# A change to a kernel

A Trainium2 kernel in raw Bass. Each change is traced through the code before it is run; then its result is given, and at the end why.

## The inputs

From the reference program:

~~~python
kernel_name = 'mk_sandwich_d2_jaxref_r8_494bf6'
~~~

The reference program's inputs, by name, type and shape:

~~~text
L0_attn_video: float32 [8, 512, 128]
L0_attn_Wq: float32 [128, 128]
L0_attn_bq: float32 [128]
L0_attn_Wk: float32 [128, 128]
L0_attn_bk: float32 [128]
L0_attn_Wv: float32 [128, 128]
L0_attn_bv: float32 [128]
L0_attn_Wo: float32 [128, 128]
L0_attn_bo: float32 [128]
L0_attn_proj: float32 [32, 8]
L0_attn_W1: float32 [512, 128]
L0_attn_b1: float32 [512]
L0_attn_W2: float32 [128, 512]
L0_attn_b2: float32 [128]
L0_attn_g2: float32 [128]
L0_attn_be2: float32 [128]
L0_attn_g3: float32 [128]
L0_attn_be3: float32 [128]
L0_ffn_in_proj_w: float32 [384, 128]
L0_ffn_in_proj_b: float32 [384]
L0_ffn_out_proj_w: float32 [128, 128]
L0_ffn_out_proj_b: float32 [128]
L0_ffn_gate_w: float32 [8, 128]
L0_ffn_gate_b: float32 [8]
L0_ffn_expert_w: float32 [8, 128, 128]
L0_ffn_expert_b: float32 [8, 128]
L0_ffn_ln1_w: float32 [128]
L0_ffn_ln1_b: float32 [128]
L0_ffn_ln2_w: float32 [128]
L0_ffn_ln2_b: float32 [128]
L1_attn_Wq: float32 [128, 128]
L1_attn_Wk: float32 [128, 128]
L1_attn_Wv: float32 [128, 128]
L1_attn_Wo: float32 [128, 128]
L1_attn_We: float32 [16, 128]
L1_ffn_gate_W: float32 [8, 128]
L1_ffn_w1_e: float32 [8, 128, 512]
L1_ffn_w3_e: float32 [8, 128, 512]
L1_ffn_w2_e: float32 [8, 512, 128]
L1_ffn_w1_s: float32 [8, 128, 64]
L1_ffn_w3_s: float32 [8, 128, 64]
L1_ffn_w2_s: float32 [8, 64, 128]
~~~

## The kernel

This version passes the check below. Parts that the changes do not touch are left out, as marked.

~~~python
from contextlib import ExitStack
import concourse.bass as bass
from concourse import mybir
F32 = mybir.dt.float32
F32R = mybir.dt.float32r
BF16 = mybir.dt.bfloat16
I32, U32 = mybir.dt.int32, mybir.dt.uint32
ALU = mybir.AluOpType
ACT = mybir.ActivationFunctionType
AXX = mybir.AxisListType.X
RMAX = bass.bass_isa.ReduceOp.max
B, S, D = 8, 512, 128
P = 128
T = S // P
H, DH = 16, 8
# ... lines 16 to 18 left out
NE = 8
LANES = 2
WIDE = 4
EPS = 1e-5
EPS_K = 1e-4
SCALE = DH ** -0.5
PADS = (NE * B * S + S) // S
class Chain:
    def __init__(self, eng, sem, per, passed):
        self.eng, self.sem, self.per, self.passed = eng, sem, per, passed
        self.b, self.n, self.base = 0, 0, 0
    def start(self, b, base=0):
        self.b, self.n, self.base = b, 0, base
    def do(self, ins):
        self.n += 1
        return ins.then_inc(self.sem, 1)
    def sync(self, but=0):
        self.eng.wait_ge(self.sem, self.b * self.per + (self.base + self.n - but))
    def end(self):
        assert self.n == self.per, f"the chain signals {self.n} times an iteration"
def bc(ap, n):
    return ap.unsqueeze(1).broadcast_to([ap.shape[0], n, ap.shape[1]])
def each(ap, n):
    return ap.unsqueeze(len(ap.shape)).broadcast_to(list(ap.shape) + [n])
def ln_stats(nc, ch, src, stats, mv):
    for t in range(T):
        ch.do(nc.vector.bn_stats(stats[:, t, :], src[:, t, :]))
    ch.sync()
    ch.eng.sem_inc(ch.passed, 1)
    for t in range(T):
        ch.do(nc.vector.bn_aggr(mv[:, t, :], stats[:, t, :]))
    ch.sync()
    return nc.vector.tensor_scalar_add(mv[:, :, 1], mv[:, :, 1], EPS)
def wide_stats(nc, ch, src, stats, mv):
    n = len(src)
    for L in range(n + 1):
# ... lines 55 to 64 left out
def ln_apply(nc, ch, dst, src, mv, rstd):
    for t in range(T):
        ch.do(nc.vector.tensor_scalar(dst[:, t, :], src[:, t, :], mv[:, t, 0:1], rstd[:, t:t + 1],
                                      ALU.subtract, ALU.mult))
# ... lines 69 to 77 left out
        def _(pool):
            numbers = sorted(sem.num for sem in sems)
            start = 0
            for n in range(1, len(numbers) + 1):
                if n == len(numbers) or numbers[n] != numbers[n - 1] + 1:
                    pool.sem_clear(range(numbers[start], numbers[n - 1] + 1))
                    start = n
def performer_layer(nc, X, ident, w, consts, padded):
    ctx = ExitStack()
    with ctx:
        sems = []
        def sem(name):
            sems.append(ctx.enter_context(nc.semaphore("pf_" + name)))
            return sems[-1]
        sb = lambda name, shape, dt=F32: ctx.enter_context(nc.sbuf_tensor("pf_" + name, shape, dt))
        sb2 = lambda name, shape, dt=F32: [sb(f"{name}{L}", shape, dt) for L in range(LANES)]
        sem2 = lambda name: [sem(f"{name}{L}") for L in range(LANES)]
# ... lines 95 to 105 left out
        ones = sb("ones", [P, 32])
        half = sb("half", [P, T])
        stats, mv, rstd = sb2("stats", [P, T, 6]), sb2("mv", [P, T, 2]), sb2("rstd", [P, T])
        y, yb, yT = sb2("y", [P, T, D]), sb2("yb", [P, T, D]), sb2("yT", [P, S])
# ... lines 110 to 121 left out
        loaded, projected, init, half_ready = sem("loaded"), sem("projected"), sem("init"), sem("half_ready")
        passed = sem("passed")
        var_ready, rstd_ready = sem2("var_ready"), sem2("rstd_ready")
        y_ready, yb_ready, yT_ps, yT_ready = sem2("y_ready"), sem2("yb_ready"), sem2("yT_ps"), sem2("yT_ready")
# ... lines 126 to 135 left out
        dve_steps, r_ready = sem2("dve_steps"), sem2("r_ready")
        PER = 4 * 3 * T - 1 + 2 * 2 + 6
        first_loads = [(wq, w["WqT"]), (wk, w["WkT"]), (wv, w["WvT"]), (bq, w["bq"]), (bk, w["bk"]),
                       (hsel, consts["hsel"]), (bv, w["bv"])]
        loads = [(bo, w["bo"]), (bmask, consts["bmask"]), (wo, w["WoT"]), (g2, w["g2"]), (be2, w["be2"]),
                 (w1, w["W1T"]), (b1, w["b1"]), (w2, w["W2T"]), (b2, w["b2"]), (g3, w["g3"]), (be3, w["be3"])]
        lanes = range(LANES)
# ... lines 143 to 152 left out
        block = ctx.enter_context(nc.Block())
# ... lines 154 to 172 left out
            def rsqrt(L, norm):
                pool.wait_ge(var_ready[L], norm + 1)
                nc.gpsimd.tensor_tensor(rstd[L][:], mv[L][:, :, 1], half[:], ALU.pow).then_inc(rstd_ready[L], 1)
# ... lines 176 to 210 left out
            def moments(L, src):
                ln_stats(nc, ch[L], src, stats[L], mv[L]).then_inc(var_ready[L], 1)
# ... lines 213 to 235 left out
                def affine(L, tile, gain, shift):
                    ch[L].do(nc.vector.tensor_tensor(tile[:], tile[:], bc(gain[:], T), ALU.mult))
                    ch[L].sync()
                    return nc.vector.tensor_tensor(tile[:], tile[:], bc(shift[:], T), ALU.add)
# ... lines 240 to 491 left out
GH = 4
NG = H // GH
CE = D // 8
HIGH, LOW = (1, 2), (0, 3)
def attention_layer(nc, X, Y, ident, w, consts, causal):
    layer = "rope_" if causal else "ctx_"
    halves = nc.dram_tensor(layer + "halves", [B, 6, D, S], F32, kind="Internal").ap()
    contexts = None if causal else nc.dram_tensor(layer + "contexts", [B, 6, CE, S], F32, kind="Internal").ap()
    guards = nc.dram_tensor(layer + "guards", [NG, P, 32], F32, kind="Internal").ap()
    KS = 96
# ... lines 502 to 508 left out
    if causal:
        STATS, AGGR, EPS_STEP, OFFSETS, NORM = 0, 1, 2, 4, 5
        AT = {"yT": 8, "rT": 12, "q": 14, "k": 15, "v": 17, "o0": 2, "o1": 10, "oT": 18, "wo": 22}
    else:
        STATS, AGGR, EPS_STEP, OFFSETS, NORM = 0, 1, 2, 4, 5
        AT = {"yT": 8, "q": 12, "k": 13, "c": 15, "v": 18, "o0": 2, "o1": 10, "oT": 17, "wo": 21}
    TURN = 6
    STATS2 = 23
    AGGR2, EPS2, OFFSETS2, NORM2 = STATS2 + 1, STATS2 + 2, STATS2 + 4, STATS2 + 6
    ctx = ExitStack()
    with ctx:
        sb = lambda name, shape, dt=F32: ctx.enter_context(nc.sbuf_tensor(layer + name, shape, dt))
        sems = []
        def sem(name):
            sems.append(ctx.enter_context(nc.semaphore(layer + name)))
            return sems[-1]
# ... lines 525 to 548 left out
        loads = [(wq, w["WqT"]), (wk, w["WkT"]), (wv, w["WvT"])]
        out_loads = [(wo, w["WoT"])]
        yT, qk, qk4 = sb("yT", [P, S]), sb("qk", [P, 2, S]), sb("qk4", [P, 4, S], F32R)
        stats, mv, rstd, nb = sb("stats", [P, T, 6]), sb("mv", [P, B, T, 2]), sb("rstd", [P, B, T]), sb("nb", [P, B, T])
        half = sb("half", [P, T])
# ... lines 554 to 559 left out
            turned, rot, rT, yb = sb("turned", [P, T, D]), sb("rot", [P, T, D]), sb("rT", [P, S]), sb("yb", [P, T, D])
            tokens = lambda c: Y[:, c * T:(c + 1) * T, :]
        else:
            we, cc, c4, y = sb("we", [P, CE]), sb("cc", [CE, 2, S]), sb("c4", [CE, 4, S], F32R), sb("y", [P, T, D])
# ... lines 564 to 567 left out
        stats2, mv2, rstd2, nb2 = sb("stats2", [P, T, 6]), sb("mv2", [P, T, 2]), sb("rstd2", [P, T]), sb("nb2", [P, T])
        loaded, out_loaded, k_clear, half_ready = sem("loaded"), sem("out_loaded"), sem("k_clear"), sem("half_ready")
# ... lines 570 to 575 left out
        dve_steps, pool_steps = sem("dve_steps"), sem("pool_steps")
        var_ready, rstd_ready, nb_ready, y_ready, turned_ready, rot_ready = sem("var_ready"), sem("rstd_ready"), sem("nb_ready"), sem("y_ready"), sem("turned_ready"), sem("rot_ready")
        yT_ps, yT_ready, rT_ps, rT_ready = sem("yT_ps"), sem("yT_ready"), sem("rT_ps"), sem("rT_ready")
# ... lines 579 to 582 left out
        var2_ready, rstd2_ready, nb2_ready, z_ready, done = sem("var2_ready"), sem("rstd2_ready"), sem("nb2_ready"), sem("z_ready"), sem("done")
        def group(b, g):
            return b + g // NG, g % NG
        within = lambda b: 0 <= b < B
        tile = lambda ap, t: ap[:, t * P:(t + 1) * P]
        by_token = lambda bank: bank[:].rearrange("p (t d) -> p t d", t=T)
        rounds = range(-2, B + 1)
        ring, side = [], []
# ... lines 591 to 601 left out
        def bank(name, b, k=0):
            return side_bank[0] if SIDE and name != "s" else s_bank[spot[name, b, k] % SR]
        ctx.callback(clear, nc, sems)
        block = ctx.enter_context(nc.Block())
# ... lines 606 to 672 left out
            def inverse_root(c):
                pool.wait_ge(var_ready, c + 1)
                nc.gpsimd.tensor_tensor(rstd[:, c], mv[:, c, :, 1], half[:], ALU.pow).then_inc(rstd_ready, 1)
            def inverse_root2(a):
                pool.wait_ge(var2_ready, a + 1)
                nc.gpsimd.tensor_tensor(rstd2[:], mv2[:, :, 1], half[:], ALU.pow).then_inc(rstd2_ready, 1)
# ... lines 679 to 805 left out
            def offsets(c):
                dve.wait_ge(rstd_ready, c + 1)
                nc.vector.scalar_tensor_tensor(nb[:, c], mv[:, c, :, 0], -1.0, rstd[:, c], ALU.mult, ALU.mult).then_inc(nb_ready, 1)
# ... lines 809 to 857 left out
            def offsets2(a):
                dve.wait_ge(rstd2_ready, a + 1)
                nc.vector.scalar_tensor_tensor(nb2[:], mv2[:, :, 0], -1.0, rstd2[:], ALU.mult, ALU.mult).then_inc(nb2_ready, 1)
# ... lines 861 to 928 left out
            def normalise(c):
                act.wait_ge(nb_ready, c + 1)
                if c and not causal:
                    act.wait_ge(yT_ps, c)
                for t in range(T):
                    last = nc.scalar.activation(tokens(c)[:, t, :], X[:, c * T + t, :], ACT.Identity, scale=rstd[:, c, t:t + 1],
                                                bias=nb[:, c, t:t + 1])
                last.then_inc(y_ready, 1)
            def keep_turned(c):
                act.wait_ge(yT_ps, c + 1)
                nc.scalar.activation(yT[:], bank("yT", c)[:], ACT.Copy).then_inc(yT_ready, 1)
# ... lines 940 to 963 left out
            def exponentials(b, n, u):
                if n % GH == 0 and u == 0 and b * NG + n // GH >= 2:
                    act.wait_ge(pv_done, (b * NG + n // GH - 1) * T)
                act.wait_ge(st_ready, (b * H + n) * 2 + u + 1)
                nc.scalar.activation(probs[n // GH % 2][:, n % GH, u * units[0]:u * units[0] + units[u]],
                                     st_bank[u][:, 0:units[u]], ACT.Exp, scale=SCALE if causal else 1.0).then_inc(p_ready, 1)
# ... lines 970 to 985 left out
            def normalise2(a):
                act.wait_ge(nb2_ready, a + 1)
                if a:
                    act.wait_ge(done, a)
                for t in range(T):
                    last = nc.scalar.activation(z[:, t, :], r[:, t, :], ACT.Identity, scale=rstd2[:, t:t + 1], bias=nb2[:, t:t + 1])
                last.then_inc(z_ready, 1)
# ... lines 993 to 1059 left out
                    last = nc.tensor.transpose(tile(bank("yT", c), t), tokens(c)[:, t, :], ident[:])
# ... lines 1061 to 1194 left out
    left = probs if k == 0 else tmp
# ... lines 1196 to 1213 left out
def gate_tokens(nc, SRC, ident, w, consts, GATES, prefix, experts=None, halves=None, values=None):
    ctx = ExitStack()
    with ctx:
        sb = lambda name, shape, dt=F32: ctx.enter_context(nc.sbuf_tensor(prefix + name, shape, dt))
        sems = []
        lanes = range(WIDE)
        IT = B // WIDE
        def sem(name):
            sems.append(ctx.enter_context(nc.semaphore(prefix + name)))
            return sems[-1]
        sb2 = lambda name, shape, dt=F32: [sb(f"{name}{L}", shape, dt) for L in lanes]
        sem2 = lambda name: [sem(f"{name}{L}") for L in lanes]
        y_bank = [ctx.enter_context(nc.psum_tensor(f"{prefix}y_bank{L}", [P, 512], F32)) for L in lanes]
        small = [ctx.enter_context(nc.psum_tensor(f"{prefix}small{L}", [P, 512], F32)) for L in lanes]
        gw, order = sb("gw", [P, NE]), sb("order", [P, NE])
        loads = [(gw, w["gateT"]), (order, consts["order"])]
        FIRST = 2
        if halves is None:
            gb, eb = sb("gb", [P, NE]), sb("eb", [NE, D])
# ... lines 1233 to 1238 left out
        stats, mv, rstd = sb2("stats", [P, T, 6]), sb2("mv", [P, T, 2]), sb2("rstd", [P, T])
        half = sb("half", [P, T])
        if halves is None:
            lg, tmp = sb("lg", [P, B * T, NE]), sb("tmp", [P, B * T, NE])
            hot, red = sb("hot", [P, 2, B * T, NE]), sb("red", [P, B * T, 2])
        loaded, half_ready, passed, dve_steps = sem("loaded"), sem("half_ready"), sem("passed"), sem("dve_steps")
        staged = [sem(f"staged{k}") for k in range(2)]
        high_ready, low_ready = sem("high_ready"), sem("low_ready")
        var_ready, rstd_ready, y_ready = sem2("var_ready"), sem2("rstd_ready"), sem2("y_ready")
        yT_ps, yf_ready, yT_kept, gate_ps = sem2("yT_ps"), sem2("yf_ready"), sem2("yT_kept"), sem2("gate_ps")
        lg_ready, e_ready, gates_ready = sem("lg_ready"), sem("e_ready"), sem("gates_ready")
        gl_ready, gT_ps, gT_ready, bias_ps, biased = sem2("gl_ready"), sem2("gT_ps"), sem2("gT_ready"), sem2("bias_ps"), sem2("biased")
        PER = (WIDE * (3 * T - 1) + WIDE if halves else 0) + WIDE
        ctx.callback(clear, nc, sems)
        block = ctx.enter_context(nc.Block())
        @block.sync
        def _(sp):
            for dst, src in loads:
                sp.dma_start(dst[:], src).then_inc(loaded, 16)
            def stage_in(e, k):
                sp.dma_start(stage[k][:, 0, :], w["w1"][e]).then_inc(staged[k], 16)
                sp.dma_start(stage[k][:, 1, :], w["w3"][e]).then_inc(staged[k], 16)
                sp.dma_start(stage[k][:, 2, :], w["w2"][e].rearrange("p c d -> p (c d)")).then_inc(staged[k], 16)
            if halves:
                for e in range(FIRST):
                    stage_in(e, e)
        @block.gpsimd
        def _(pool):
            nc.gpsimd.memset(half[:], -0.5).then_inc(half_ready, 1)
            pool.wait_ge(half_ready, 1)
            if halves:
                with pool.Fori(0, IT) as i:
                    for L in lanes:
                        pool.wait_ge(var_ready[L], i + 1)
                        nc.gpsimd.tensor_tensor(rstd[L][:], mv[L][:, :, 1], half[:], ALU.pow).then_inc(rstd_ready[L], 1)
# ... lines 1274 to 1294 left out
        def _(dve):
            ch = Chain(dve, dve_steps, PER, passed)
            with dve.Fori(0, IT) as i:
                ch.start(i)
                tiles = [bass.ds((i * WIDE + L) * T, T) for L in lanes]
                if halves:
                    for L, last in enumerate(wide_stats(nc, ch, [SRC[:, tiles[L], :] for L in lanes], stats, mv)):
                        last.then_inc(var_ready[L], 1)
                    for L in lanes:
                        x = SRC[:, tiles[L], :]
                        dve.wait_ge(rstd_ready[L], i + 1)
# ... lines 1306 to 1310 left out
                        last.then_inc(y_ready[L], 1)
# ... lines 1312 to 1315 left out
                else:
                    for L in lanes:
                        nc.vector.tensor_copy(y[L][:], SRC[:, tiles[L], :]).then_inc(y_ready[L], 1)
                dve.wait_ge(loaded, 16 * len(loads))
                for L in lanes:
                    dve.wait_ge(gate_ps[L], i + 1)
                    logits = small[L][:, 0:T * NE].rearrange("p (t e) -> p t e", e=NE)
# ... lines 1323 to 1328 left out
            if halves:
                for e in range(FIRST):
                    dve.wait_ge(high_ready, e + 1)
                    nc.vector.tensor_tensor(low[:, e], stage[e][:], high[:, e].bitcast(F32), ALU.subtract).then_inc(low_ready, 1)
            else:
                ch.start(0, IT * PER)
                ch.sync()
                shift_logits(nc, ch, lg, red).then_inc(lg_ready, 1)
# ... lines 1337 to 1340 left out
                keep_chosen(nc, ch, lg, hot, GATES).then_inc(gates_ready, 1)
                dve.wait_ge(gates_ready, 1)
                with dve.Fori(0, IT) as i:
                    for L in lanes:
                        nc.vector.tensor_copy(gl[L][:], GATES[:, bass.ds((i * WIDE + L) * T, T), :]).then_inc(gl_ready[L], 1)
                    for L in lanes:
                        own = SRC[:, bass.ds((i * WIDE + L) * T, T), :]
                        dve.wait_ge(bias_ps[L], i + 1)
                        nc.vector.tensor_tensor(own, y_bank[L][:].rearrange("p (t d) -> p t d", t=T), own, ALU.add).then_inc(biased[L], 1)
        @block.tensor
        def _(pe):
            with pe.Fori(0, IT) as i:
                for L in lanes:
                    pe.wait_ge(y_ready[L], i + 1)
# ... lines 1355 to 1357 left out
                pe.wait_ge(loaded, 16 * len(loads))
# ... lines 1359 to 1366 left out
            if not halves:
                pe.wait_ge(lg_ready, 1)
                with pe.Fori(0, IT) as i:
                    for L in lanes:
                        pe.wait_ge(gl_ready[L], i + 1)
                        for t in range(T):
                            last = nc.tensor.transpose(small[L][0:NE, t * P:(t + 1) * P], gl[L][:, t, :], ident[:])
                        last.then_inc(gT_ps[L], 1)
                    for L in lanes:
                        pe.wait_ge(gT_ready[L], i + 1)
                        for t in range(T):
                            last = nc.tensor.matmul(y_bank[L][:, t * P:(t + 1) * P], gT[L][:, t * P:(t + 1) * P], eb[:],
                                                    start=True, stop=True)
# ... lines 1380 to 1512 stand in the diff
    G, GN = 2, B * T // 2
    DX = D + 2
    XR, YR, RING, LAG, WR = 5, 3, 4, 3, 3
    TILES = [("shared", b) for b in range(FRONT)] + [("routed", j) for j in range(NT)] + [("shared", b) for b in range(FRONT, B)]
    N = len(TILES)
    LOADS = [None] + list(range(NT)) + ([None] if FRONT < B else [])
    uses = [0 if k == "shared" and n < FRONT else n + 1 if k == "routed" else NT + 1 for k, n in TILES]
    last_use = {s: max(i for i in range(N) if uses[i] == s) for s in range(len(LOADS))}
    routed_before = lambda i: sum(1 for k, _ in TILES[:i] if k == "routed")
    M = N * FC
    ctx = ExitStack()
    with ctx:
        sems = []
        def sem(name):
            sems.append(ctx.enter_context(nc.semaphore("sw_" + name)))
            return sems[-1]
        sb = lambda name, shape, dt=F32: ctx.enter_context(nc.sbuf_tensor("sw_" + name, shape, dt))
        ps = lambda name: ctx.enter_context(nc.psum_tensor("sw_" + name, [P, 512], F32))
        xs, ys = consts["xs"], nc.dram_tensor("sw_ys", [2 * B * S, D], F32, kind="Internal").ap()
# ... lines 1532 to 1534 left out
        logits = d_bank
        gw, order, tables, marks = sb("gw", [P, NE]), sb("order", [P, NE]), sb("tables", [P, 3, P]), sb("marks", [P, NE + 64 + NT + NE])
        upper, before, same, ones = (sb(n, [P, P], BF16) for n in ("upper", "before", "same", "ones"))
        ids, half = sb("ids", [P, B * T, 2]), sb("half", [P, T])
        YT, rows = sb("YT", [P, B * S]), sb("rows", [P, B * T, 2, DX])
        lg, tmp = sb("lg", [P, B * T, NE]), sb("tmp", [P, B * T, NE])
        hot, red = sb("hot", [P, 2, B * T, NE]), sb("red", [P, B * T, 2])
# ... lines 1542 to 1555 left out
        chosen = [rows[:, b * T:(b + 1) * T, :, 0:D] for b in range(B)]
        stats, mv, rstd, nb = sb("stats", [P, 2, T, 6]), sb("mv", [P, 2 * B, T, 2]), sb("rstd", [P, 2 * B, T]), sb("nb", [P, 2 * B, T])
        first_loaded, tables_loaded, ids_loaded, half_ready = sem("first_loaded"), sem("tables_loaded"), sem("ids_loaded"), sem("half_ready")
        tables_ready, ones_ready, ids_ready = sem("tables_ready"), sem("ones_ready"), sem("ids_ready")
        dve_steps, passed = sem("dve_steps"), sem("passed")
        var_ready, rstd_ready, nb_ready, y_ready, copied = sem("var_ready"), sem("rstd_ready"), sem("nb_ready"), sem("y_ready"), sem("copied")
        flip_ps, yT_ready, logit_ps = sem("flip_ps"), sem("yT_ready"), sem("logit_ps")
# ... lines 1563 to 1570 left out
        halfway, added, z_ready, done, out_stored = sem("halfway"), sem("added"), sem("z_ready"), sem("done"), sem("out_stored")
# ... lines 1572 to 1581 left out
        block = ctx.enter_context(nc.Block())
        @block.sync
        def _(sp):
# ... lines 1585 to 1620 left out
            def turn(b):
                pe.wait_ge(y_ready, b + 1)
                if b >= 4:
                    pe.wait_ge(yT_ready, b - 3)
                for t in range(T):
                    last = nc.tensor.transpose(tile(flips[b % 4], t), rows[:, b * T + t, 0, 0:D], ident[:])
                last.then_inc(flip_ps, 1)
# ... lines 1628 to 1717 left out
            def normalise(b):
                act.wait_ge(nb_ready, b + 1)
                for t in range(T):
                    last = nc.scalar.activation(rows[:, b * T + t, 0, 0:D], X[:, b * T + t, :], ACT.Identity, scale=rstd[:, b, t:t + 1],
                                                bias=nb[:, b, t:t + 1])
                last.then_inc(y_ready, 1)
# ... lines 1724 to 1805 left out
            def rsqrt(n):
                pool.wait_ge(var_ready, n + 1)
                nc.gpsimd.tensor_tensor(rstd[:, n], mv[:, n, :, 1], half[:], ALU.pow).then_inc(rstd_ready, 1)
# ... lines 1809 to 1860 left out
        def _(dve):
            ch = Chain(dve, dve_steps, 0, passed)
            ch.start(0)
            def moments(n, src):
                for t in range(T):
                    last = nc.vector.bn_stats(stats[:, n % 2, t, :], src[:, t, :])
                ch.do(last)
                ch.sync()
                for t in range(T):
                    last = nc.vector.bn_aggr(mv[:, n, t, :], stats[:, n % 2, t, :])
                ch.do(last)
                ch.sync()
                nc.vector.tensor_scalar_add(mv[:, n, :, 1], mv[:, n, :, 1], EPS).then_inc(var_ready, 1)
            def offsets(n):
                dve.wait_ge(rstd_ready, n + 1)
                nc.vector.scalar_tensor_tensor(nb[:, n], mv[:, n, :, 0], -1.0, rstd[:, n], ALU.mult, ALU.mult).then_inc(nb_ready, 1)
# ... lines 1877 to 1976 left out
            def second_sum(b):
                dve.wait_ge(halfway, b + 1)
                pair = chosen[b]
                nc.vector.tensor_tensor(pair[:, :, 0, :], pair[:, :, 0, :], pair[:, :, 1, :], ALU.add).then_inc(added, 1)
                dve.wait_ge(added, b + 1)
            def residual(b):
                dve.wait_ge(z_ready, b + 1)
                x = X[:, b * T:(b + 1) * T, :]
                nc.vector.tensor_tensor(x, x, chosen[b][:, :, 1, :], ALU.add).then_inc(done, 1)
            moments(0, X[:, 0:T, :])
            for b in range(B):
# ... lines 1988 to 1993 left out
                if b == 1:
                    dve.wait_ge(tables_loaded, 16 * len(table_loads))
                    for k, dst in enumerate((upper, before, same)):
                        nc.vector.tensor_copy(dst[:], tables[:, k, :]).then_inc(tables_ready, 1)
# ... lines 1998 to 2036 left out
def build(nc, dram, out):
    ctx = ExitStack()
    with ctx:
        X = ctx.enter_context(nc.sbuf_tensor("X", [P, B * T, D], F32))
        ident = ctx.enter_context(nc.sbuf_tensor("ident", [P, P], F32))
        x_loaded, padded = ctx.enter_context(nc.semaphore("x_loaded")), ctx.enter_context(nc.semaphore("padded"))
        consts = dict(dram, xs=nc.dram_tensor("sw_xs", [PADS * S, D + 2], F32, kind="Internal").ap())
        first = slice(0, LANES * T)
        x_dram = dram["video"].rearrange("b (t p) d -> p (b t) d", p=P)
        with nc.Block() as block:
            @block.sync
            def _(sp):
                sp.dma_start(ident[:], dram["ident"]).then_inc(x_loaded, 16)
                sp.dma_start(X[:, first, :], x_dram[:, first, :]).then_inc(x_loaded, 16)
# ... lines 2051 to 2059 stand in the diff
    import numpy as np
    i = {k: np.asarray(v) for k, v in i.items()}
    con = np.ascontiguousarray
    rows = lambda a: con(np.broadcast_to(a.reshape(1, -1), (P, a.size)))
    col = lambda a: con(a.reshape(-1, P).T)
    chunks = lambda a: con(a.reshape(-1, P, a.shape[-1]).transpose(1, 0, 2))
    d = {"video": i["L0_attn_video"]}
    p = "L0_attn_"
    for n in ("Wq", "Wk", "Wv", "Wo", "W1"):
# ... lines 2069 to 2073 left out
    for n in ("bv", "bo", "b2", "g2", "be2", "g3", "be3"):
        d[p + n] = rows(i[p + n])
    p = "L0_ffn_"
    order = np.arange(D).reshape(H, DH).T.reshape(-1)
    for n, k in (("q", 0), ("k", 1), ("v", 2)):
        own = k * D + (np.arange(D) if n == "v" else order)
        d[p + "W" + n + "T"] = con(i[p + "in_proj_w"][own].T)
        d[p + "b" + n] = (rows if n == "v" else col)(i[p + "in_proj_b"][own])
# ... lines 2082 to 2088 stand in the diff
    for n in ("Wq", "Wk", "Wv", "Wo", "We"):
        d[p + n + "T"] = con((i[p + n][order] if n in ("Wq", "Wk") else i[p + n]).T)
    p = "L1_ffn_"
    d[p + "gateT"] = con(i[p + "gate_W"].T)
    parts = [np.concatenate([i[p + n + "_e"], i[p + n + "_s"].transpose(1, 0, 2).reshape(1, D, F)]) for n in ("w1", "w3")]
    parts.append(np.concatenate([i[p + "w2_e"], i[p + "w2_s"].reshape(1, F, D)]).reshape(NE + 1, FC, P, D).transpose(0, 2, 1, 3).reshape(NE + 1, P, F))
    d[p + "all"] = con(np.stack(parts, axis=2))
    f = np.float32
# ... lines 2097 to 2119 left out
def kernel(**inputs):
# ... lines 2121 to 2125 left out
    dram = {k: nc.dram_tensor("in_" + k, a.shape, mybir.dt.from_np(a.dtype), kind="ExternalInput").ap()
# ... lines 2127 to 2131 left out
~~~

## The check

Each version is built for the chip and then run in the instruction-level simulator with its race detector on. The run must end, and the outputs must be finite and agree with the reference within bounds. A version can fail by a data race, a semaphore race, a deadlock, NaN or inf, wrong values, a read of memory that it has not written, or a refusal by the build. The simulator fills memory that was never written with NaN and refuses most reads of bytes that still belong to an earlier tile.

## Change 1, to the kernel above

~~~diff
--- before.py
+++ after.py
@@ -1380,133 +1380,347 @@
                         last.then_inc(bias_ps[L], 1)
                     for L in lanes:
                         pe.wait_ge(biased[L], i + 1)
-def mixture_layer(nc, X, Y, ident, w, consts):
+def mixture_weights(nc, ctx, w, consts):
+    sb = lambda name, shape: ctx.enter_context(nc.sbuf_tensor("mo_" + name, shape, F32))
+    loaded = ctx.enter_context(nc.semaphore("mo_loaded"))
+    we, gw, gb, order, gain, shift = sb("we", [P, NE * D]), sb("gw", [P, NE]), sb("gb", [P, NE]), sb("order", [P, NE]), sb("gain", [P, D]), sb("shift", [P, D])
+    loads = [(we, w["expertT"]), (gw, w["gateT"]), (gb, w["gate_b"]), (order, consts["order"]), (gain, w["ln2_w"]), (shift, w["ln2_b"])]
+    with nc.Block() as block:
+        @block.sync
+        def _(sp):
+            for dst, src in loads:
+                sp.dma_start(dst[:], src).then_inc(loaded, 16)
+    return we, gw, gb, order, gain, shift, loaded, len(loads)
+def mixture_layer(nc, X, Y, ident, weights, w, consts):
+    DX = 5
+    AX = NE - DX
+    GB = 2
+    GT = GB * T
+    SLOTS = T * DX
+    BANKS = 3
+    STATS, AGGR, EPS_SLOT, OFFSETS = 10, 12, 14, 19
+    STATS2, AGGR2, EPS2, OFFSETS2, RESIDUAL = 15, 17, 19, 2, 18
+    LOGITS, GATES = 14, 3
+    we, gw, gb, order, gain, shift, mix_loaded, n_loads = weights
     ctx = ExitStack()
     with ctx:
-        gates = ctx.enter_context(nc.sbuf_tensor("mo_gates", [P, B * T, NE], F32))
-        YT = ctx.enter_context(nc.sbuf_tensor("mo_YT", [P, B * S], F32))
-        gate_tokens(nc, Y, ident, w, consts, gates, "mg_", values=YT)
+        sb = lambda name, shape, dt=F32: ctx.enter_context(nc.sbuf_tensor("mo_" + name, shape, dt))
         sems = []
         def sem(name):
             sems.append(ctx.enter_context(nc.semaphore("mo_" + name)))
             return sems[-1]
-        lanes = range(LANES)
-        sb = lambda name, shape, dt=F32: ctx.enter_context(nc.sbuf_tensor("mo_" + name, shape, dt))
-        sb2 = lambda name, shape, dt=F32: [sb(f"{name}{L}", shape, dt) for L in lanes]
-        sem2 = lambda name: [sem(f"{name}{L}") for L in lanes]
-        pb = [[ctx.enter_context(nc.psum_tensor(f"mo_pb{L}{i}", [P, 1024], F32)) for i in range(2)] for L in lanes]
-        we, gain, shift = sb("we", [P, NE * D]), sb("gain", [P, D]), sb("shift", [P, D])
-        loads = [(gain, w["ln2_w"]), (shift, w["ln2_b"])]
-        yT, g = sb2("yT", [P, S]), sb2("g", [P, T, NE])
-        acc, z = sb2("acc", [P, T, D]), sb2("z", [P, T, D])
-        stats, mv, rstd = sb2("stats", [P, T, 6]), sb2("mv", [P, T, 2]), sb2("rstd", [P, T])
+        pb = [ctx.enter_context(nc.psum_tensor(f"mo_pb{k}", [P, NE * D], F32)) for k in range(BANKS)]
+        side = ctx.enter_context(nc.psum_tensor("mo_side", [P, S], F32))
+        lp = ctx.enter_context(nc.psum_tensor("mo_lp", [P, S], F32))
+        ones, eb, ebr, eb3 = sb("ones", [P, P], BF16), sb("eb", [P, NE * D]), sb("ebr", [P, NE * D]), sb("eb3", [P, NE * D], BF16)
+        xT = sb("xT", [P, B, S])
+        lg, tmp, gates = sb("lg", [P, B * T, NE]), sb("tmp", [P, B * T, NE]), sb("gates", [P, B * T, NE])
+        hot, red = sb("hot", [P, 2, B * T, NE]), sb("red", [P, B * T, 2])
+        aw, acc = [sb(f"aw{k}", [P, AX, T, D]) for k in range(2)], [sb(f"acc{k}", [P, T, D]) for k in range(2)]
+        q, z = sb("q", [P, T, D]), [sb(f"z{k}", [P, T, D]) for k in range(2)]
+        n1, n2 = [sb(f"n1{k}", [P, T, D]) for k in range(2)], sb("n2", [P, T, D])
+        stats, stats2 = sb("stats", [P, T, 6]), sb("stats2", [P, T, 6])
+        mv, mv2 = sb("mv", [P, B, T, 2]), sb("mv2", [P, B, T, 2])
+        rstd, rstd2, nb, nb2 = sb("rstd", [P, B, T]), sb("rstd2", [P, B, T]), sb("nb", [P, B, T]), sb("nb2", [P, B, T])
         half = sb("half", [P, T])
-        we_loaded = sem("we_loaded")
-        loaded, half_ready, passed = sem("loaded"), sem("half_ready"), sem("passed")
-        yT_ready, ex_ps, ex_used, dve_steps = sem2("yT_ready"), sem2("ex_ps"), sem2("ex_used"), sem2("dve_steps")
-        var_ready, rstd_ready, z_ready, z_done = sem2("var_ready"), sem2("rstd_ready"), sem2("z_ready"), sem2("z_done")
-        scaled = sem2("scaled")
-        PER = 1 + T * NE - 2 + 6 * T - 1 + 1
+        half_ready, dve_steps, pool_steps = sem("half_ready"), sem("dve_steps"), sem("pool_steps")
+        ones_ready, eb_loaded, eb_ready = sem("ones_ready"), sem("eb_loaded"), sem("eb_ready")
+        xT_ps, xT_ready, lp_ready, shifted, exp_ready, gates_ready = sem("xT_ps"), sem("xT_ready"), sem("lp_ready"), sem("shifted"), sem("exp_ready"), sem("gates_ready")
+        ex_ps, added, weighted, z_ready = sem("ex_ps"), sem("added"), sem("weighted"), sem("z_ready")
+        var_ready, rstd_ready, nb_ready, n1_ready, y_ready = sem("var_ready"), sem("rstd_ready"), sem("nb_ready"), sem("n1_ready"), sem("y_ready")
+        var2_ready, rstd2_ready, nb2_ready, n2_ready, done = sem("var2_ready"), sem("rstd2_ready"), sem("nb2_ready"), sem("n2_ready"), sem("done")
+        within = lambda b: 0 <= b < B
+        tile = lambda ap, t: ap[:, t * P:(t + 1) * P]
+        turned = lambda c: pb[BANKS - 1][:, 0:S] if c == 1 else side[:]
+        rounds = range(B + 3)
         ctx.callback(clear, nc, sems)
         block = ctx.enter_context(nc.Block())
         @block.sync
         def _(sp):
-            for k in range(2):
-                cols = slice(k * 512, (k + 1) * 512)
-                sp.dma_start(we[:, cols], w["expertT"][:, cols]).then_inc(we_loaded, 16)
-            for dst, src in loads:
-                sp.dma_start(dst[:], src).then_inc(loaded, 16)
+            sp.dma_start(eb[:], w["expert_b"]).then_inc(eb_loaded, 16)
+        @block.tensor
+        def _(pe):
+            def turn(c):
+                if c >= 2:
+                    pe.wait_ge(xT_ready, c)
+                for t in range(T):
+                    last = nc.tensor.transpose(tile(turned(c), t), Y[:, c * T + t, :], ident[:])
+                last.then_inc(xT_ps, 1)
+            def logits(c):
+                pe.wait_ge(xT_ready, c + 1)
+                if c == 0:
+                    pe.wait_ge(mix_loaded, 16 * n_loads)
+                if c >= GB:
+                    pe.wait_ge(shifted, c // GB)
+                for t in range(T):
+                    k = (c % GB * T + t) * NE
+                    last = nc.tensor.matmul(lp[:, k:k + NE], tile(xT[:, c], t), gw[:], start=True, stop=True)
+                last.then_inc(lp_ready, 1)
+            def experts(b, t):
+                n = b * T + t
+                if n >= BANKS:
+                    pe.wait_ge(added, n - BANKS + 1)
+                    pe.wait_ge(weighted, n - BANKS + 1)
+                for k in range(2):
+                    cols = slice(k * 512, (k + 1) * 512)
+                    nc.tensor.matmul(pb[n % BANKS][:, cols], tile(xT[:, b], t), we[:, cols], start=True, stop=False)
+                if n == 0:
+                    pe.wait_ge(ones_ready, 1)
+                    pe.wait_ge(eb_ready, 1)
+                for k in range(2):
+                    cols = slice(k * 512, (k + 1) * 512)
+                    last = nc.tensor.matmul(pb[n % BANKS][:, cols], ones[:], eb3[:, cols], start=False, stop=True)
+                last.then_inc(ex_ps, 1)
+            turn(0)
+            turn(1)
+            logits(0)
+            logits(1)
+            for b in range(B):
+                ahead = b % GB == 0 and b + GB < B
+                for t in range(T):
+                    experts(b, t)
+                    if ahead and t == 0:
+                        turn(b + 2)
+                    if ahead and t == 1:
+                        logits(b + 2)
+                        turn(b + 3)
+                    if ahead and t == 2:
+                        logits(b + 3)
         @block.gpsimd
         def _(pool):
+            ch = Chain(pool, pool_steps, 0, None)
+            ch.start(0)
+            def inverse_root(a):
+                if a == 0:
+                    pool.wait_ge(half_ready, 1)
+                pool.wait_ge(var_ready, a + 1)
+                nc.gpsimd.tensor_tensor(rstd[:, a], mv[:, a, :, 1], half[:], ALU.pow).then_inc(rstd_ready, 1)
+            def inverse_root2(a):
+                pool.wait_ge(var2_ready, a + 1)
+                nc.gpsimd.tensor_tensor(rstd2[:, a], mv2[:, a, :, 1], half[:], ALU.pow).then_inc(rstd2_ready, 1)
+            def add_weighted(a):
+                pool.wait_ge(weighted, (a + 1) * T)
+                ch.sync()
+                ch.do(nc.gpsimd.tensor_tensor(q[:], aw[a % 2][:, 0], aw[a % 2][:, 1], ALU.add))
+                ch.sync()
+                ch.do(nc.gpsimd.tensor_tensor(q[:], q[:], aw[a % 2][:, 2], ALU.add))
+                ch.sync()
+                pool.wait_ge(added, (a + 1) * T)
+                if a >= 2:
+                    pool.wait_ge(n1_ready, a - 1)
+                nc.gpsimd.tensor_tensor(z[a % 2][:], q[:], acc[a % 2][:], ALU.add).then_inc(z_ready, 1)
+            def affine(a):
+                pool.wait_ge(n1_ready, a + 1)
+                ch.do(nc.gpsimd.tensor_tensor(n1[a % 2][:], n1[a % 2][:], bc(gain[:], T), ALU.mult))
+                ch.sync()
+                nc.gpsimd.tensor_tensor(n1[a % 2][:], n1[a % 2][:], bc(shift[:], T), ALU.add).then_inc(y_ready, 1)
+            nc.gpsimd.memset(ones[:], 1.0).then_inc(ones_ready, 1)
             nc.gpsimd.memset(half[:], -0.5).then_inc(half_ready, 1)
-            pool.wait_ge(half_ready, 1)
-            with pool.Fori(0, B // LANES) as i:
-                def rsqrt(L, k):
-                    pool.wait_ge(var_ready[L], i * 2 + k + 1)
-                    nc.gpsimd.tensor_tensor(rstd[L][:], mv[L][:, :, 1], half[:], ALU.pow).then_inc(rstd_ready[L], 1)
-                for L in lanes:
-                    rsqrt(L, 0)
-                pool.wait_ge(loaded, 16 * len(loads))
-                for L in lanes:
-                    pool.wait_ge(z_ready[L], i + 1)
-                    nc.gpsimd.tensor_tensor(z[L][:], z[L][:], bc(gain[:], T), ALU.mult).then_inc(scaled[L], 1)
-                    pool.wait_ge(scaled[L], i + 1)
-                    nc.gpsimd.tensor_tensor(z[L][:], z[L][:], bc(shift[:], T), ALU.add).then_inc(z_done[L], 1)
-                for L in lanes:
-                    rsqrt(L, 1)
+            for b in rounds:
+                if within(b - 1):
+                    add_weighted(b - 1)
+                if within(b - 2):
+                    affine(b - 2)
+                if within(b - 1):
+                    inverse_root(b - 1)
+                if within(b - 2):
+                    inverse_root2(b - 2)
         @block.vector
         def _(dve):
-            ch = [Chain(dve, dve_steps[L], PER, passed) for L in lanes]
-            with dve.Fori(0, B // LANES) as i:
-                tiles = [bass.ds((i * LANES + L) * T, T) for L in lanes]
-                def combine(L, pair):
-                    dve.wait_ge(ex_ps[L], i * 2 + pair + 1)
-                    for e in range(NE):
-                        for k in range(2):
-                            t = 2 * pair + k
-                            ch[L].sync(but=1 if e else 0)
-                            before = Y[:, tiles[L], :][:, t, :] if e == 0 else acc[L][:, t, :]
-                            last = nc.vector.scalar_tensor_tensor(acc[L][:, t, :], pb[L][k][:, e * D:(e + 1) * D],
-                                                                  g[L][:, t, e:e + 1], before, ALU.mult, ALU.add)
-                            if k == 0 or e < NE - 1:
-                                ch[L].do(last)
-                    last.then_inc(ex_used[L], 1)
-                for L in lanes:
-                    ch[L].start(i)
-                    ch[L].do(nc.vector.tensor_copy(g[L][:], gates[:, tiles[L], :]))
-                for pair in range(2):
-                    for L in lanes:
-                        combine(L, pair)
-                for L in lanes:
-                    dve.wait_ge(ex_used[L], i * 2 + 2)
-                    ln_stats(nc, ch[L], acc[L], stats[L], mv[L]).then_inc(var_ready[L], 1)
-                for L in lanes:
-                    dve.wait_ge(rstd_ready[L], i * 2 + 1)
+            ch = Chain(dve, dve_steps, 0, None)
+            ch.start(0)
+            gate_step, tile_step = [0] * (B // GB), [0] * (B * T)
+            def split_bias():
+                dve.wait_ge(eb_loaded, 16)
+                ch.do(nc.vector.tensor_copy(eb3[:], eb[:]))
+                ch.sync()
+                ch.do(nc.vector.tensor_tensor(ebr[64:128, :], eb[64:128, :], eb3[64:128, :], ALU.subtract))
+                ch.sync()
+                ch.do(nc.vector.tensor_copy(eb3[64:128, :], ebr[64:128, :]))
+                ch.sync()
+                ch.do(nc.vector.tensor_tensor(ebr[96:128, :], ebr[96:128, :], eb3[96:128, :], ALU.subtract))
+                ch.sync()
+                nc.vector.tensor_copy(eb3[96:128, :], ebr[96:128, :]).then_inc(eb_ready, 1)
+            def gate(G, i):
+                tiles = slice(G * GT, (G + 1) * GT)
+                l, p = lg[:, tiles, :], tmp[:, tiles, :]
+                top, low = red[:, tiles, 0], red[:, tiles, 1]
+                if i not in (1, 4):
+                    dve.wait_ge(dve_steps, gate_step[G])
+                if i == 1:
+                    dve.wait_ge(lp_ready, (G + 1) * GB)
+                    ch.do(nc.vector.tensor_tensor(l, lp[:, 0:GT * NE].rearrange("p (t e) -> p t e", e=NE), bc(gb[:], GT), ALU.add))
+                if i == 2:
+                    ch.do(nc.vector.tensor_reduce(top, l, AXX, ALU.max))
+                if i == 3:
+                    nc.vector.tensor_tensor(l, l, each(top, NE), ALU.subtract).then_inc(shifted, 1)
+                if i == 4:
+                    dve.wait_ge(exp_ready, G + 1)
+                    ch.do(nc.vector.tensor_reduce(low, l, AXX, ALU.add))
+                if i == 5:
+                    ch.do(nc.vector.reciprocal(top, low))
+                if i == 6:
+                    ch.do(nc.vector.tensor_tensor(l, l, each(top, NE), ALU.mult))
+                for k in range(2):
+                    left, chosen, step = p if k else l, hot[:, k, tiles], i - (13 if k else 7)
+                    if step == 0:
+                        ch.do(nc.vector.tensor_reduce(top, left, AXX, ALU.max))
+                    if step == 1:
+                        ch.do(nc.vector.tensor_tensor(chosen, left, each(top, NE), ALU.is_equal))
+                    if step == 2:
+                        ch.do(nc.vector.tensor_tensor(chosen, chosen, bc(order[:], GT), ALU.mult))
+                    if step == 3:
+                        ch.do(nc.vector.tensor_reduce(low, chosen, AXX, ALU.max))
+                    if step == 4:
+                        ch.do(nc.vector.tensor_tensor(chosen, chosen, each(low, NE), ALU.is_equal))
+                if i == 12:
+                    ch.do(nc.vector.scalar_tensor_tensor(p, hot[:, 0, tiles], -2.0, l, ALU.mult, ALU.add))
+                if i == 18:
+                    ch.do(nc.vector.tensor_tensor(hot[:, 0, tiles], hot[:, 0, tiles], hot[:, 1, tiles], ALU.add))
+                if i == 19:
+                    nc.vector.tensor_tensor(gates[:, tiles, :], hot[:, 0, tiles], l, ALU.mult).then_inc(gates_ready, 1)
+                gate_step[G] = ch.n
+            def add_expert(n, e):
+                b, t = n // T, n % T
+                mine = acc[b % 2][:, t, :]
+                if e == 0:
+                    dve.wait_ge(ex_ps, n + 1)
+                    if t == 0 and b % GB == 0:
+                        dve.wait_ge(gates_ready, b // GB + 1)
+                    if t == 0 and b >= 2:
+                        dve.wait_ge(z_ready, b - 1)
+                else:
+                    dve.wait_ge(dve_steps, tile_step[n])
+                if e == DX - 1:
+                    dve.wait_ge(weighted, n + 1)
+                last = nc.vector.scalar_tensor_tensor(mine, pb[n % BANKS][:, e * D:(e + 1) * D], gates[:, n, e:e + 1],
+                                                      mine if e else Y[:, n, :], ALU.mult, ALU.add)
+                if e == DX - 1:
+                    last.then_inc(added, 1)
+                else:
+                    ch.do(last)
+                tile_step[n] = ch.n
+            def moments(a, k):
+                if k == 0:
+                    dve.wait_ge(z_ready, a + 1)
                     for t in range(T):
-                        last = nc.vector.tensor_scalar(z[L][:, t, :], acc[L][:, t, :], mv[L][:, t, 0:1], rstd[L][:, t:t + 1],
-                                                       ALU.subtract, ALU.mult)
-                        if t < T - 1:
-                            ch[L].do(last)
-                    last.then_inc(z_ready[L], 1)
-                for L in lanes:
-                    dve.wait_ge(z_done[L], i + 1)
-                    ln_stats(nc, ch[L], z[L], stats[L], mv[L]).then_inc(var_ready[L], 1)
-                for L in lanes:
-                    dve.wait_ge(rstd_ready[L], i * 2 + 2)
-                    ln_apply(nc, ch[L], acc[L], z[L], mv[L], rstd[L])
-                for L in lanes:
-                    ch[L].sync()
-                    x = X[:, tiles[L], :]
-                    ch[L].do(nc.vector.tensor_tensor(x, x, acc[L][:], ALU.add))
-                for L in lanes:
-                    ch[L].sync()
-                    ch[L].end()
+                        last = nc.vector.bn_stats(stats[:, t, :], z[a % 2][:, t, :])
+                    ch.do(last)
+                if k == 1:
+                    ch.sync()
+                    for t in range(T):
+                        last = nc.vector.bn_aggr(mv[:, a, t, :], stats[:, t, :])
+                    ch.do(last)
+                if k == 2:
+                    ch.sync()
+                    nc.vector.tensor_scalar_add(mv[:, a, :, 1], mv[:, a, :, 1], EPS).then_inc(var_ready, 1)
+            def offsets(a):
+                dve.wait_ge(rstd_ready, a + 1)
+                nc.vector.scalar_tensor_tensor(nb[:, a], mv[:, a, :, 0], -1.0, rstd[:, a], ALU.mult, ALU.mult).then_inc(nb_ready, 1)
+            def moments2(a, k):
+                if k == 0:
+                    dve.wait_ge(y_ready, a + 1)
+                    for t in range(T):
+                        last = nc.vector.bn_stats(stats2[:, t, :], n1[a % 2][:, t, :])
+                    ch.do(last)
+                if k == 1:
+                    ch.sync()
+                    for t in range(T):
+                        last = nc.vector.bn_aggr(mv2[:, a, t, :], stats2[:, t, :])
+                    ch.do(last)
+                if k == 2:
+                    ch.sync()
+                    nc.vector.tensor_scalar_add(mv2[:, a, :, 1], mv2[:, a, :, 1], EPS).then_inc(var2_ready, 1)
+            def offsets2(a):
+                dve.wait_ge(rstd2_ready, a + 1)
+                nc.vector.scalar_tensor_tensor(nb2[:, a], mv2[:, a, :, 0], -1.0, rstd2[:, a], ALU.mult, ALU.mult).then_inc(nb2_ready, 1)
+            def residual(a):
+                dve.wait_ge(n2_ready, a + 1)
+                x = X[:, a * T:(a + 1) * T, :]
+                nc.vector.tensor_tensor(x, x, n2[:], ALU.add).then_inc(done, 1)
+            split_bias()
+            dve.wait_ge(mix_loaded, 16 * n_loads)
+            for i in range(1, 20):
+                gate(0, i)
+            for b in rounds:
+                for s in range(SLOTS):
+                    n, k = b * T + s // DX, s % DX
+                    own, e = (n, k // 2) if k % 2 else (n - 1, k // 2 + 2)
+                    if 0 <= own < B * T:
+                        add_expert(own, e)
+                    for i in (1, 2, 3):
+                        if b % GB == 0 and b + GB < B and s == LOGITS + 2 * (i - 1):
+                            gate(b // GB + 1, i)
+                    if b % GB == 1 and b + 1 < B and 0 <= s - GATES < 16:
+                        gate((b + 1) // GB, s - GATES + 4)
+                    if within(b - 1):
+                        for i, slot in enumerate((STATS, AGGR, EPS_SLOT)):
+                            if s == slot:
+                                moments(b - 1, i)
+                        if s == OFFSETS:
+                            offsets(b - 1)
+                    if within(b - 2):
+                        for i, slot in enumerate((STATS2, AGGR2, EPS2)):
+                            if s == slot:
+                                moments2(b - 2, i)
+                    if within(b - 3):
+                        if s == OFFSETS2:
+                            offsets2(b - 3)
+                        if s == RESIDUAL:
+                            residual(b - 3)
         @block.scalar
         def _(act):
-            with act.Fori(0, B // LANES) as i:
-                for L in lanes:
-                    nc.scalar.activation(yT[L][:], YT[:, bass.ds((i * LANES + L) * S, S)], ACT.Copy).then_inc(yT_ready[L], 1)
-                for L in lanes:
-                    act.wait_ge(ex_ps[L], i * 2 + 2)
-        @block.tensor
-        def _(pe):
-            pe.wait_ge(we_loaded, 32)
-            with pe.Fori(0, B // LANES) as i:
-                for pair in range(2):
-                    for L in lanes:
-                        if pair == 0:
-                            pe.wait_ge(yT_ready[L], i + 1)
-                        else:
-                            pe.wait_ge(ex_used[L], i * 2 + 1)
-                        for k in range(2):
-                            t = 2 * pair + k
-                            for half_row in range(2):
-                                cols = slice(half_row * 512, (half_row + 1) * 512)
-                                last = nc.tensor.matmul(pb[L][k][:, cols], yT[L][:, t * P:(t + 1) * P], we[:, cols],
-                                                        start=True, stop=True)
-                        last.then_inc(ex_ps[L], 1)
-                for L in lanes:
-                    pe.wait_ge(ex_used[L], i * 2 + 2)
+            def keep_turned(c):
+                act.wait_ge(xT_ps, c + 1)
+                nc.scalar.activation(xT[:, c], turned(c), ACT.Copy).then_inc(xT_ready, 1)
+            def exponentials(G):
+                tiles = slice(G * GT, (G + 1) * GT)
+                act.wait_ge(shifted, G + 1)
+                nc.scalar.activation(lg[:, tiles, :], lg[:, tiles, :], ACT.Exp).then_inc(exp_ready, 1)
+            def weigh(b, t):
+                n = b * T + t
+                act.wait_ge(ex_ps, n + 1)
+                if t == 0:
+                    act.wait_ge(gates_ready, b // GB + 1)
+                    if b >= 2:
+                        act.wait_ge(z_ready, b - 1)
+                for k in range(AX):
+                    e = DX + k
+                    last = nc.scalar.activation(aw[b % 2][:, k, t, :], pb[n % BANKS][:, e * D:(e + 1) * D], ACT.Copy,
+                                                scale=gates[:, n, e:e + 1])
+                last.then_inc(weighted, 1)
+            def normalise(a):
+                act.wait_ge(nb_ready, a + 1)
+                if a >= 2:
+                    act.wait_ge(n2_ready, a - 1)
+                for t in range(T):
+                    last = nc.scalar.activation(n1[a % 2][:, t, :], z[a % 2][:, t, :], ACT.Identity, scale=rstd[:, a, t:t + 1],
+                                                bias=nb[:, a, t:t + 1])
+                last.then_inc(n1_ready, 1)
+            def normalise2(a):
+                act.wait_ge(nb2_ready, a + 1)
+                if a:
+                    act.wait_ge(done, a)
+                for t in range(T):
+                    last = nc.scalar.activation(n2[:, t, :], n1[a % 2][:, t, :], ACT.Identity, scale=rstd2[:, a, t:t + 1],
+                                                bias=nb2[:, a, t:t + 1])
+                last.then_inc(n2_ready, 1)
+            keep_turned(0)
+            keep_turned(1)
+            exponentials(0)
+            for b in rounds:
+                ahead = b % GB == 0 and b + GB < B
+                for t in range(T):
+                    if within(b):
+                        if b % GB == 1 and b + 1 < B and t == 0:
+                            exponentials((b + 1) // GB)
+                        weigh(b, t)
+                    if within(b - 2) and t == 0:
+                        normalise(b - 2)
+                    if ahead and t in (1, 2):
+                        keep_turned(b + 1 + t)
+                    if within(b - 3) and t == 1:
+                        normalise2(b - 3)
 def routed_layer(nc, X, ident, w, consts, out, padded):
     FRONT = 8
     NT, SEG, NONE = 23, B * S, 1 << 20
@@ -2051,9 +2265,10 @@
                 sp.wait_ge(x_loaded, 32)
         w = lambda prefix: {k[len(prefix):]: v for k, v in dram.items() if k.startswith(prefix)}
         performer_layer(nc, X, ident, w("L0_attn_"), consts, padded)
-        with nc.sbuf_tensor("Y", [P, B * T, D], F32) as Y:
+        with nc.sbuf_tensor("Y", [P, B * T, D], F32) as Y, ExitStack() as held:
+            weights = mixture_weights(nc, held, w("L0_ffn_"), dram)
             attention_layer(nc, X, Y, ident, w("L0_ffn_"), dram, True)
-            mixture_layer(nc, X, Y, ident, w("L0_ffn_"), dram)
+            mixture_layer(nc, X, Y, ident, weights, w("L0_ffn_"), dram)
         attention_layer(nc, X, None, ident, w("L1_attn_"), dram, False)
         routed_layer(nc, X, ident, w("L1_ffn_"), consts, out, padded)
 def layouts(i):
@@ -2082,7 +2297,8 @@
     d[p + "WoT"] = con(i[p + "out_proj_w"].T)
     d[p + "gateT"] = con(i[p + "gate_w"].T)
     d[p + "expertT"] = con(i[p + "expert_w"].transpose(2, 0, 1)).reshape(D, NE * D)
-    d[p + "expert_b"] = i[p + "expert_b"]
+    d[p + "expert_b"] = np.zeros((P, NE * D), np.float32)
+    d[p + "expert_b"][[0, 64, 96]] = i[p + "expert_b"].reshape(1, NE * D)
     for n in ("out_proj_b", "gate_b", "ln1_w", "ln1_b", "ln2_w", "ln2_b"):
         d[p + n] = rows(i[p + n])
     p = "L1_attn_"
~~~

### Trace

1. Inventory, in diff order.
 - `mixture_weights` is new. It creates six SBUF tensors (`mo_we`, `mo_gw`, `mo_gb`, `mo_order`, `mo_gain`, `mo_shift`), semaphore `mo_loaded` and a Block issuing six DMAs of +16.
 - `mixture_layer` is rewritten. It uses PSUM `pb` (3 × [P,1024]), `side` and `lp`, the bf16 bias split, and `xT`, gates, `aw`, `acc`, `q`, `z`, `n1`, `n2`, with five engine programs unrolled over 8 batches.
 - The calls to `gate_tokens` and the old loops are removed.
 - `build` adds `held`, and the weights load before the causal attention.
 - `layouts` makes `expert_b` a [128,1024] array with rows 0, 64 and 96 filled.

2. Space. PSUM: 3 × 4 KiB + 2 + 2 KiB = 16 KiB, all eight banks. In SBUF the mixture takes roughly 60 KiB beside X and Y at 16 KiB each, well below 208 KiB. Attention gains about 5.1 KiB, but its total cannot be formed because allocations are left out.

3. Is the bias split right? `eb3` is first bf16(eb) everywhere. `ebr[64:128]` is eb − eb3, then `eb3[64:128]` is its bf16. `ebr[96:128]` loses that again and `eb3[96:128]` takes the rest. Rows 0, 64 and 96 are therefore high, middle and low parts. `ones` sums them and every other row is zero. Both SBUF inputs start in one quadrant. `ch.sync()` stands between dependent steps, and `eb_ready` gates PE. The start=True pair clears bank 0 and bank 1 of `pb` separately, and the start=False pair then adds. Weighting (expert + bias) by the gate equals the old sum.

4. PE and ACT start. `turn(0)` goes to `side`, `turn(1)` to `pb[2][:, 0:512]`. `experts(0,2)` overwrites `pb[2]`. Could ACT still be reading it? `logits(1)` waited `xT_ready` ≥ 2 earlier on PE, so no. `turn(2)` also waits for 2. `logits(2)` reuses `lp` after `shifted` ≥ 1, which follows DVE's `lp` read at i=1.

5. Bank sharing. DVE reads experts 0–4 (columns 0–639) and ACT 5–7 (640–1023). Bank 1 of each pair starts at 512, so expert 4 shares it with ACT. Does that collide? `if e == DX - 1: dve.wait_ge(weighted, n + 1)` puts DVE after ACT; experts 0–3 stay in bank 0. PE reuse at n=3 waits `added` ≥ 1 and `weighted` ≥ 1.

6. Gate chain. Steps 1–19 cover logits, max, shift, exp, sum, reciprocal, probabilities, two top choices, mask and product. i=4 waits `exp_ready`, the others `gate_step[G]`. For b=0 the slots s=14, 16, 18 run `gate(1,1..3)`; the first needs `lp_ready` ≥ 4. PE issues `logits(3)` after `experts(0,2)`, needing `keep_turned(3)`, which ACT runs after `weigh(0,2)`. None of these needs DVE past s=14. For b=1, s=3..18 run i=4..19, and `exponentials(1)` precedes `weigh(1,0)`. At b=2, s=1 needs `gates_ready` ≥ 2, raised at b=1, s=18. At b=4, group 3 repeats the shape.

7. Slot order. k=1, 3 give experts 0, 1 of tile n; k=0, 2, 4 give experts 2, 3, 4 of tile n−1. Tile 31 finishes at b=8, s=4. `tile_step[n]` waits for each earlier sum.

8. Norm pipeline, middle round b=4. Pool's `add_weighted(3)` needs tile 15 added, at DVE s=4. `moments(3)` starts s=10. `affine(2)` needs ACT `normalise(2)`, whose `nb_ready` 3 came at round 3, s=19. `moments2(2)` starts s=15. `offsets(3)` at s=19 needs `inverse_root(3)`, which follows `affine(2)`. `normalise2(1)` needs `offsets2(1)` at s=2, and `residual(1)` comes at s=18. No cycle. The last round b=10 runs `offsets2(7)` and `residual(7)`.

9. Reuse. `aw` and `acc` wait `z_ready` ≥ b−1. `z` waits `n1_ready` ≥ a−1, and `n1` waits `n2_ready` ≥ a−1. `n2` waits `done` ≥ a. Is the next write of `q` after the read by the z sum? `inverse_root(a)` waits `var_ready`, which follows `z_ready` through DVE, so it is. `gain` and `shift` reach Pool through DVE's `mix_loaded` wait, carried by the later signals.

10. New names. `mo_loaded` does not clash, and `mix_loaded` is 96 = 16·6. `expert_b` now matches `eb`.

11. What becomes of `mo_loaded` afterwards? It is made by `ctx.enter_context(nc.semaphore("mo_loaded"))` on `held`, outside any `sems` list. Every layer shown runs `ctx.callback(clear, nc, sems)` before its semaphores are released, and `clear` resets only the numbers in that list. `x_loaded` and `padded` live until the kernel ends, so they never needed it. `mo_loaded` is released when the `with ... as held` body ends, holding 96, before `attention_layer(..., False)` allocates its own.

12. Consequence in the next layer. If the released number is handed out again, its new owner starts at 96. The first `sem` call printed there is `loaded`; a wait of 48 for the three weights printed in `loads` would be met by the old six increments. The Trainium skill's DMA page says a DMA semaphore must be 0 at first DMA use, and no printed line makes it so. Allocation order and any reset at release are not shown; the explicit `clear` callbacks suggest that release does not reset.

13. Weighing. Inside the mixture, the waits, banks and values close; its riskiest access is expert 4's shared bank, closed by the `weighted` wait. The one open fault is the uncleared `mo_loaded`, reusable by the second attention layer, where old and new increments could meet one wait. The forecast is a semaphore race there, with a pass quite possible if the number is reset or not reused.

Verdict before the run: it fails with a semaphore race (chance of passing: 46 in 100).

### Result

The version passed the check. It also gave the right result on a Trainium2 chip.

## Why change 1 passed

A near version failed with a data race:

~~~text
PsumBankConflict: PSUM bank conflict (core 0): DVE READ(mo_pb0) and the earlier Activation READ(mo_pb0) both use PSUM bank 1, partitions 0-31, and nothing orders them: the earlier instruction is Activation instruction #582 and engine DVE is only synchronized with Activation instructions through #579.
Prior Instruction I-9839 : ACT Activation out=[dt.float32@mo_aw0_set+1024:[[1536, 128], [1, 128]]] in=[dt.float32@mo_pb0_set+896:[[1024, 128], [1, 128]], 0, dt.float32@mo_gates_set+7:[[256, 128], [1, 1]], 0] func=ActivationFunctionType.Copy  update:S[mo_weighted]++1
[cut]
~~~

From that version to this one:

~~~diff
--- before.py
+++ after.py
@@ -1592,4 +1592,6 @@
                 else:
                     dve.wait_ge(dve_steps, tile_step[n])
+                if e == DX - 1:
+                    dve.wait_ge(weighted, n + 1)
                 last = nc.vector.scalar_tensor_tensor(mine, pb[n % BANKS][:, e * D:(e + 1) * D], gates[:, n, e:e + 1],
                                                       mine if e else Y[:, n, :], ALU.mult, ALU.add)
~~~

The easiest place to break is expert 4. DVE sums experts 0 to 4 and ACT weighs 5 to 7. A 512-column fp32 bank boundary puts expert 4, columns 512 to 639, in the second bank with ACT's 640 to 1023.

The skill's PSUM page says two engines may not use one bank and quadrant at once, even when both read and their columns differ.

In `add_expert`, `if e == DX - 1:` followed by `dve.wait_ge(weighted, n + 1)` holds DVE back. `weighted` rises on the last of ACT's three reads of tile n. Experts 0 to 3 stay in the first bank and need no such wait.

The near version lacks just those two lines. Its message names ACT #582, reading `mo_pb0_set+896` with gate `+7`: expert 7 of tile 0, the instruction that updates `mo_weighted`. DVE was synchronized only through #579. The DVE read is named only by tensor and bank; it is likely expert 4 of tile 0, DVE's only slice there. #579 is likely `exponentials(0)`, reached through `exp_ready`.

PE's reuse of a bank set waits on both `added` and `weighted`.

The trace in hindsight. Step 5 found the real risk and closed it. Steps 11 and 12 went wrong in weight: "If the released number is handed out again, its new owner starts at 96" became the forecast. The code prints neither a reuse of that number nor what release does, and step 12 inferred a missing reset merely from the explicit `clear` callbacks.

Step 6 also slips in a detail: "the others `gate_step[G]`" does not hold for i=1, which `if i not in (1, 4):` exempts and which waits for `lp_ready` instead. "Every layer shown runs `ctx.callback(clear, nc, sems)`" is also too wide: that line is printed for `attention_layer`, `gate_tokens` and `mixture_layer`, not for the performer or routed layer. The "wait of 48" is inferred from three `loads`; no such wait is printed.

Printed facts justified only an open question: six increments give 96, and both uses of `mix_loaded` wait for all 96, so `mo_loaded` itself is sound. The passing version still leaves `mo_loaded` out of any `sems` list, and the check reported nothing. Whether its number is reused or reset stays unproven.

To carry over. When a change splits one PSUM tile between two reading engines, map each slice to its 512-column fp32 bank and find the wait that orders the engines in any shared bank. Do not let a suspicion about an unprinted allocator outweigh closed checks.
